# A change to a kernel

A Trainium2 kernel in raw Bass for eight cores. Each change is traced through the code before it is run; then its result is given, and at the end why.

## The inputs

From the reference program:

~~~python
kernel_name = 'mk_flamingo_gated_d4_seqx_r8_5a6b1c'
~~~

The reference program's inputs, by name, type and shape, before any split over the cores:

~~~text
x: float32 [8, 56, 256]
ctx_2048: float32 [8, 1500, 256]
mask_BxS2_ik0: int32 [8, 1500]
mask_BxS2_bf1: bool [8, 1500]
g_xattn: float32 [4]
g_ffn: float32 [4]
L0_xattn_Wq: float32 [256, 256]
L0_xattn_bq: float32 [256]
L0_xattn_Wk: float32 [256, 256]
L0_xattn_bk: float32 [256]
L0_xattn_Wv: float32 [256, 256]
L0_xattn_bv: float32 [256]
L0_xattn_Wo: float32 [256, 256]
L0_xattn_bo: float32 [256]
L0_xattn_ln_gamma: float32 [256]
L0_xattn_ln_beta: float32 [256]
L0_xattn_residual_scale: float32 []
L0_ffn_w_gate_router: float32 [8, 256]
L0_ffn_w_gate_proj: float32 [8, 96, 256]
L0_ffn_w_up_proj: float32 [8, 96, 256]
L0_ffn_w_down_proj: float32 [8, 256, 96]
L1_xattn_Wq: float32 [256, 256]
L1_xattn_Wk: float32 [256, 64]
L1_xattn_Wv: float32 [256, 64]
L1_xattn_Wo: float32 [256, 256]
L1_ffn_gate_w: float32 [32, 256]
L1_ffn_Wg: float32 [32, 96, 256]
L1_ffn_Wu: float32 [32, 96, 256]
L1_ffn_Wd: float32 [32, 256, 96]
L2_xattn_Wq: float32 [256, 256]
L2_xattn_Wg: float32 [256, 256]
L2_xattn_bg: float32 [256]
L2_xattn_Wkv: float32 [512, 256]
L2_xattn_Wo: float32 [256, 256]
L2_ffn_W_router: float32 [256, 8]
L2_ffn_We_gate: float32 [8, 256, 176]
L2_ffn_We_up: float32 [8, 256, 176]
L2_ffn_We_down: float32 [8, 176, 256]
L2_ffn_Ws_gate: float32 [256, 352]
L2_ffn_Ws_up: float32 [256, 352]
L2_ffn_Ws_down: float32 [352, 256]
L3_xattn_Wq: float32 [256, 256]
L3_xattn_bq: float32 [256]
L3_xattn_Wkv: float32 [256, 512]
L3_xattn_bkv: float32 [512]
L3_xattn_Wp: float32 [256, 256]
L3_xattn_bp: float32 [256]
L3_ffn_wa: float32 [256, 16]
L3_ffn_rg: float32 [16, 256, 128]
L3_ffn_rgb: float32 [16, 128]
L3_ffn_rw1: float32 [16, 256, 128]
L3_ffn_rb1: float32 [16, 128]
L3_ffn_rw2: float32 [16, 128, 256]
L3_ffn_rb2: float32 [16, 256]
L3_ffn_sg: float32 [2, 256, 128]
L3_ffn_sgb: float32 [2, 128]
L3_ffn_sw1: float32 [2, 256, 128]
L3_ffn_sb1: float32 [2, 128]
L3_ffn_sw2: float32 [2, 128, 256]
L3_ffn_sb2: float32 [2, 256]
~~~

## The kernel

This version passes the check below. Parts that the changes do not touch are left out, as marked.

~~~python
import math
import numpy as np
import concourse.bass as bass
from concourse import mybir
from contextlib import ExitStack
FP32 = mybir.dt.float32
BF16 = mybir.dt.bfloat16
U32 = mybir.dt.uint32
I32 = mybir.dt.int32
U8 = mybir.dt.uint8
U16 = mybir.dt.uint16
ALU = mybir.AluOpType
ACT = mybir.ActivationFunctionType
X_AXIS = mybir.AxisListType.X
XY_AXES = mybir.AxisListType.XY
N_CORES = 8
B, S, D = 8, 56, 256
TP = 64
P2 = 2 * TP
T = 1500
KP, KN = 125, 12
KC = 500
H, HD = 16, 16
KT = D // 128
EPS_LN = 1e-5
ROUND = 12582912.0
BANK = 512
def wait(engine, semaphore, value):
    if value > 0:
        engine.wait_ge(semaphore, value)
# ... lines 31 to 35 left out
    def sb(self, name, shape, dt=FP32):
        return (self.region or self.kept).enter_context(self.nc.sbuf_tensor(name, shape, dt))
    def sem(self, name):
        return self.kept.enter_context(self.nc.semaphore(name))
    def link(self, instruction):
        self.dve_steps += 1
        instruction.then_inc(self.dve_step, 1)
        self.nc.vector.wait_ge(self.dve_step, self.dve_steps)
# ... lines 44 to 49 left out
        self.P, self.name, self.stack = P, name, ExitStack()
    def sb(self, name, shape, dt=FP32):
        return self.stack.enter_context(self.P.nc.sbuf_tensor(f"{self.name}_{name}", shape, dt))
# ... lines 53 to 56 left out
        self.P = P
        P.x, P.xn = P.sb("x", [P2, D]), P.sb("xn", [P2, D])
        P.xnT = P.sb("xnT", [128, KT, P2])
        P.norm_stats, P.norm_mean_var = P.sb("norm_stats", [P2, 6]), P.sb("norm_mean_var", [P2, 2])
        P.norm_var_eps, P.norm_sd, P.norm_rstd = P.sb("norm_var_eps", [P2, 1]), P.sb("norm_sd", [P2, 1]), P.sb("norm_rstd", [P2, 1])
        P.ident, P.pair_sum = P.sb("ident", [128, 128]), P.sb("pair_sum", [128, 128])
        P.ident16 = P.sb("ident16", [128, 128], BF16)
        P.consts = P.sb("consts", [128, 4 + 32 + 2 + 1])
        P.head_mask, P.iota, P.half_mask, P.row3 = P.consts[:, 0:4], P.consts[:, 4:36], P.consts[:, 36:38], P.consts[:, 38:39]
        P.table_trials = P.sb("table_trials", [1, 32])
        self.raw = P.sb("raw_gates", [128, 9])
        P.gates = P.sb("gates", [128, 9])
        P.x_loaded, P.consts_loaded = P.sem("x_loaded"), P.sem("consts_loaded")
        P.ident16_ready, P.gates_done = P.sem("ident16_ready"), P.sem("gates_done")
        P.ctx_loaded = P.sem("ctx_loaded")
        P.x_done, P.dve_step = P.sem("x_done"), P.sem("dve_step")
        P.norm_var, P.norm_std, P.norm_xn = P.sem("norm_var"), P.sem("norm_std"), P.sem("norm_xn")
        P.norm_turned, P.xnT_ready = P.sem("norm_turned"), P.sem("xnT_ready")
    def sync(self, sp):
        P = self.P
# ... lines 77 to 83 left out
        P = self.P
# ... lines 85 to 87 left out
        P, nc = self.P, self.P.nc
# ... lines 89 to 97 left out
        self.P, self.n = P, stage + 1
        self.turned = [P.ps[:, 7 - c, 0:P2] for c in range(KT)]
    def vector(self, dve):
        P, nc, n = self.P, self.P.nc, self.n
# ... lines 102 to 114 left out
        P, nc, n = self.P, self.P.nc, self.n
# ... lines 116 to 120 left out
        P, nc, n = self.P, self.P.nc, self.n
# ... lines 122 to 124 left out
        P, nc, n = self.P, self.P.nc, self.n
# ... lines 126 to 135 left out
        self.P, self.early_pairs = P, early_pairs
        P.weights = self
        self.early = [self.slot(r) for r in range(self.SHARED)]
        self.late = list(self.early)
        P.w_loaded = [P.sem(f"w_loaded{r}") for r in range(self.EARLY_RING)]
        P.up_done, P.down_done = P.sem("up_done"), P.sem("down_done")
    def slot(self, r):
        sb = self.P.sb
# ... lines 144 to 148 left out
        self.keys, self.x3 = keys, x3
# ... lines 150 to 162 left out
        P = self.P
# ... lines 164 to 178 left out
class Ffn:
    UP_BANKS, LEAD = (0, 1, 7, 5), 2
    UP_RING = len(UP_BANKS)
    def __init__(self, P, k, first, E, n, F, routing, per, biased=False):
        self.P, self.k, self.first, self.E, self.n, self.F = P, k, first, E, n, F
# ... lines 184 to 186 left out
        sb = lambda name, shape, dt=FP32: P.sb(f"f{k}_{name}", shape, dt)
# ... lines 188 to 208 left out
        self.turn_ps = [P.ps[0:F, 2 + b, 0:P2] for b in range(2)]
# ... lines 210 to 212 left out
        P, k = self.P, self.k
# ... lines 214 to 218 left out
        P, nc, F, k = self.P, self.P.nc, self.F, self.k
# ... lines 220 to 268 left out
        P, nc, F, k = self.P, self.P.nc, self.F, self.k
# ... lines 270 to 295 left out
        P, nc, E, k, link = self.P, self.P.nc, self.E, self.k, self.P.link
# ... lines 297 to 313 left out
    def route(self, dve):
        P, nc, E, k, link = self.P, self.P.nc, self.E, self.k, self.P.link
# ... lines 316 to 363 left out
        by_copy = self.w_blk[:].rearrange("p (i t) -> p i t", t=2)
# ... lines 365 to 370 left out
class Xattn0:
    HH, HQ, VW, NB, RING = 8, 4, 32, 4, 3
    def __init__(self, P):
        self.P = P
        self.norm = Norm(P, 0)
        sb, sem = lambda name, *a: P.sb("x0_" + name, *a), lambda name: P.sem("x0_" + name)
# ... lines 377 to 385 left out
        self.score_done, self.clip_done, self.exp_done, self.pv_done = sem("score_done"), sem("clip_done"), sem("exp_done"), sem("pv_done")
        self.num_done, self.den_done, self.taken, self.o_done = sem("num_done"), sem("den_done"), sem("taken"), sem("o_done")
        self.var_ready, self.std_ready = sem("var_ready"), sem("std_ready")
        self.score_ps = [P.ps[:, 3 + 2 * p:5 + 2 * p, :] for p in range(2)]
        self.out_ps = P.ps[:, 7, :]
    N_LOADS = 11
    def allocate(self):
        P = self.P
# ... lines 394 to 399 left out
        self.num, self.den, self.rden, self.unit = (s.sb(n, [128, self.NB * S]) for n in ("num", "den", "rden", "unit"))
        self.oT = s.sb("oT", [128, self.NB, TP])
# ... lines 402 to 416 left out
        last = u - self.RING
# ... lines 418 to 421 left out
    def tensor(self, pe, next_layer):
        P, nc = self.P, self.P.nc
# ... lines 424 to 451 left out
        def weigh(n):
            pe.wait_ge(self.exp_done, n + 1)
            for head in range(H):
                g, k = head % self.NB, head // self.NB
                h, r, a = head // self.HH, head // self.HQ % 2, head % self.HQ
                last = nc.tensor.matmul(self.out_ps[self.VW * g:self.VW * (g + 1), k * S:(k + 1) * S], self.v[:, n, head, :],
                                        self.probs[n % 2][:, r, h * self.HQ + a, :], start=(n == 0), stop=(n == KN - 1),
                                        skip_group_check=True)
# ... lines 460 to 481 left out
        P, nc = self.P, self.P.nc
# ... lines 483 to 488 left out
        P, nc = self.P, self.P.nc
# ... lines 490 to 499 left out
        P, nc = self.P, self.P.nc
# ... lines 501 to 524 left out
    def vector(self, dve, keys, next_layer):
        P, nc, link = self.P, self.P.nc, self.P.link
# ... lines 527 to 541 left out
        for n in range(KN):
            dve.wait_ge(self.score_done, n + 1)
            wait(dve, self.exp_done, n - 1)
            nc.vector.tensor_scalar(self.clipped[n % 2][:].rearrange("p h a q -> p h (a q)"), self.score_ps[n % 2][0:KP, :, 0:self.HH * S], -200.0, 200.0,
                                    ALU.max, ALU.min).then_inc(self.clip_done, 1)
        dve.wait_ge(self.pv_done, KN)
        nc.vector.tensor_copy(self.num[:], self.out_ps[:, 0:self.NB * S]).then_inc(self.num_done, 1)
# ... lines 549 to 555 left out
        nc.vector.tensor_tensor(self.oT[:, :, 0:S], self.num[:].rearrange("p (k q) -> p k q", q=S),
                                self.unit[:].rearrange("p (k q) -> p k q", q=S), ALU.mult).then_inc(self.taken, 1)
# ... lines 558 to 563 left out
        nc.vector.tensor_scalar(self.var_eps[:], self.mean_var[:, 1:2], EPS_LN, None, ALU.add).then_inc(self.var_ready, 1)
# ... lines 565 to 569 left out
        nc.vector.scalar_tensor_tensor(P.x[:], delta[:], P.gates[:, 0:1], P.x[:], ALU.mult, ALU.add).then_inc(P.x_done, 1)
class Xattn1:
    G, HG, GD, VW, MASKED, HIDDEN = 4, 4, 64, 32, -2.0 ** 100, -80.0
    PAIRS = 8
# ... lines 574 to 576 left out
    def __init__(self, P):
        self.P = P
        self.norm = Norm(P, 2)
        sb, sem = lambda name, *a: P.sb("x1_" + name, *a), lambda name: P.sem("x1_" + name)
# ... lines 581 to 589 left out
        self.first_done, self.max_done, self.pick_cleared, self.pick_ready = sem("first_done"), sem("max_done"), sem("pick_cleared"), sem("pick_ready")
        self.shift_done, self.shifted = sem("shift_done"), sem("shifted")
        self.score_done, self.exp_done, self.pv_done = sem("score_done"), sem("exp_done"), sem("pv_done")
        self.num_done, self.den_done, self.out_taken, self.o_done = sem("num_done"), sem("den_done"), sem("out_taken"), sem("o_done")
        self.shift_ps, self.out_ps, self.den_ps = P.ps[:, 6, 0:2 * P2], P.ps[:, 7, 0:self.WQ], P.ps[:, 7, 256:256 + self.WQ]
# ... lines 595 to 597 left out
        P = self.P
        s = Scratch(P, "x1")
        self.qx, self.qx_shifted = s.sb("qx", [128, self.HG * TP]), s.sb("qx_shifted", [128, self.HG * TP])
        self.largest, self.pick = s.sb("largest", [P2, 2, self.THIRDS, self.G]), s.sb("pick", [P2, 2, 128])
        self.probs = [s.sb(f"probs{p}", [KP, self.G, self.WQ]) for p in range(2)]
        self.num, self.rden = s.sb("num", [128, self.WQ]), s.sb("rden", [128, self.WQ])
        self.oT = s.sb("oT", [128, self.HG, TP])
# ... lines 605 to 613 left out
    def project(self, pe, c3):
        P, nc = self.P, self.P.nc
# ... lines 616 to 618 left out
        keys = slice(c3 * KC, (c3 + 1) * KC)
        for c in range(KT):
            nc.tensor.matmul(P.ps[:, 1 + c3, 0:KC], self.wk[:, c, :], P.ctxT[:, c, keys], start=(c == 0), stop=False)
        nc.tensor.matmul(P.ps[:, 1 + c3, 0:KC], self.k_pick[:], self.k_rows[:, keys], start=False, stop=True).then_inc(self.proj_done, 1)
    def take_projection(self, act, c3):
        P, nc = self.P, self.P.nc
        act.wait_ge(self.proj_done, c3 + 1)
        nc.scalar.activation(self.kx[:, c3 * KC:(c3 + 1) * KC], P.ps[:, 1 + c3, 0:KC], ACT.Copy).then_inc(self.proj_taken, 1)
    def vector_mask(self, dve):
        nc, link = self.P.nc, self.P.link
# ... lines 629 to 631 left out
        nc.vector.tensor_scalar(self.ebias[:], self.escale[:], -1.0, -self.HIDDEN, ALU.add, ALU.mult).then_inc(self.mask_ready, 1)
# ... lines 633 to 637 left out
    def gpsimd_pick(self, pool):
        nc = self.P.nc
        pool.wait_ge(self.P.x_done, 2)
        nc.gpsimd.memset(self.pick[:], 0.0).then_inc(self.pick_cleared, 1)
# ... lines 642 to 648 left out
    def tensor(self, pe):
        P, nc = self.P, self.P.nc
# ... lines 651 to 657 left out
        for u in range(2 * self.THIRDS * self.G):
            g, c3, t = u % self.G, u // self.G % self.THIRDS, u // self.G // self.THIRDS
            rows = slice(g * 32, (g + 1) * 32)
            if u % 2 == 0:
                wait(pe, self.max_done, u // 2 - 3)
            nc.tensor.matmul(self.bank(u), self.qx[rows, t * P2:(t + 1) * P2], self.kx[rows, c3 * KC:(c3 + 1) * KC], start=True, stop=True).then_inc(self.first_done, 1)
        pe.wait_ge(self.pick_ready, 1)
# ... lines 665 to 669 left out
        def scores(u):
            n, half = divmod(u, 2)
            wait(pe, self.exp_done, u - 2)
# ... lines 673 to 677 left out
            last.then_inc(self.score_done, 1)
        def weigh(n):
            pe.wait_ge(self.exp_done, 2 * n + 2)
# ... lines 681 to 683 left out
            last.then_inc(self.pv_done, 1)
# ... lines 685 to 694 left out
        nc.tensor.matmul(self.den_ps, self.den_pick[:], self.num[:], start=True, stop=True, skip_group_check=True).then_inc(self.den_done, 1)
        pe.wait_ge(self.out_taken, 1)
# ... lines 697 to 700 left out
    def scalar(self, act):
        P, nc = self.P, self.P.nc
        self.norm.scalar(act, ACT.Exp)
        act.wait_ge(self.mask_ready, 1)
        for u in range(2 * KN):
            n, half = divmod(u, 2)
            act.wait_ge(self.score_done, u + 1)
            wait(act, self.pv_done, n - 1)
            nc.scalar.activation(self.probs[n % 2][:, 2 * half:2 * half + 2, :], P.ps[0:KP, 2 * (u % 3):2 * (u % 3) + 2, 0:self.WQ], ACT.Exp,
                                 bias=self.ebias[:, n:n + 1], scale=self.escale[:, n:n + 1]).then_inc(self.exp_done, 1)
    def vector(self, dve):
        P, nc, link = self.P, self.P.nc, self.P.link
# ... lines 713 to 716 left out
        nc.vector.scalar_tensor_tensor(self.qx[:], P.ps[:, 5, 0:self.HG * TP], 0.25, self.q_rows[:], ALU.mult, ALU.add).then_inc(self.q_taken, 1)
        dve.wait_ge(self.pick_cleared, 2)
        for v in range(self.THIRDS * self.G):
            g, c3, t = 2 * v % self.G, 2 * v // self.G % self.THIRDS, 2 * v // self.G // self.THIRDS
            dve.wait_ge(self.first_done, 2 * v + 2)
            nc.vector.tensor_reduce(self.largest[:, t, c3, g:g + 2], P.ps[:, 2 * (v % 4):2 * (v % 4) + 2, 0:KC], X_AXIS, ALU.max).then_inc(self.max_done, 1)
        dve.wait_ge(self.max_done, self.THIRDS * self.G)
        nc.vector.tensor_reduce(self.picked(HD + 3), self.largest[:].rearrange("p t c g -> p t g c"), X_AXIS, ALU.max, negate=True).then_inc(self.pick_ready, 1)
        dve.wait_ge(self.q_taken, 1)
        dve.wait_ge(self.shift_done, 1)
        nc.vector.tensor_tensor(self.qx_shifted[:], self.qx[:], self.shift_ps, ALU.add).then_inc(self.shifted, 1)
        dve.wait_ge(self.pv_done, KN)
        nc.vector.tensor_copy(self.num[:], self.out_ps).then_inc(self.num_done, 1)
        dve.wait_ge(self.den_done, 1)
        link(nc.vector.reciprocal(self.rden[:], self.den_ps))
        nc.vector.tensor_tensor(self.oT[:, :, 0:S], self.num[:].rearrange("p (a q) -> p a q", q=S), self.rden[:].rearrange("p (a q) -> p a q", q=S),
                                ALU.mult).then_inc(self.out_taken, 1)
        dve.wait_ge(self.o_done, 1)
        nc.vector.scalar_tensor_tensor(P.x[:], P.ps[:, 0, 0:D], P.gates[:, 1:2], P.x[:], ALU.mult, ALU.add).then_inc(P.x_done, 1)
class Xattn2:
    RING = 3
    N_LOADS = 6
    def __init__(self, P):
        self.P = P
        self.norm = Norm(P, 4)
        sb, sem = lambda name, *a: P.sb("x2_" + name, *a), lambda name: P.sem("x2_" + name)
# ... lines 743 to 746 left out
        self.kv_done, self.low_done, self.relu_done, self.exp_done = (sem(n) for n in ("kv_done", "low_done", "relu_done", "exp_done"))
# ... lines 748 to 752 left out
        self.out_ps = P.ps[:, 5, 0:4 * TP].rearrange("p (h w t) -> p h w t", h=2, w=2)
    def allocate(self):
        P = self.P
        s = Scratch(P, "x2")
        self.fq, self.lq, self.eq, self.gateT, self.oT = (s.sb(n, [128, 2, TP]) for n in ("fq", "lq", "eq", "gateT", "oT"))
# ... lines 758 to 760 left out
        self.rden = s.sb("rden", [128, 2, TP])
# ... lines 762 to 768 left out
    def tensor(self, pe):
        P, nc = self.P, self.P.nc
        pe.wait_ge(P.x_done, 5)
        pe.wait_ge(self.loaded, 16 * self.N_LOADS)
        def project(n):
            wait(pe, self.v_done, n - 1)
            wait(pe, self.low_done, n - 1)
# ... lines 776 to 810 left out
    def scalar(self, act):
        P, nc = self.P, self.P.nc
# ... lines 813 to 815 left out
        nc.scalar.activation(self.eq[:], self.lq[:], ACT.Exp).then_inc(self.q_exp, 1)
        for n in range(KN):
            r = n % self.RING
            act.wait_ge(self.kv_done, n + 1)
            wait(act, self.fk_done, n - 2)
            nc.scalar.activation(self.pos[r][:], self.k_ps[n % 2], ACT.Relu).then_inc(self.relu_done, 1)
            act.wait_ge(self.low_done, n + 1)
            nc.scalar.activation(self.ek[r][:], self.low[r][:], ACT.Exp).then_inc(self.exp_done, 1)
# ... lines 824 to 828 left out
    def vector(self, dve):
        P, nc, link = self.P, self.P.nc, self.P.link
# ... lines 831 to 837 left out
        nc.vector.tensor_tensor(self.fq[:], self.fq[:], self.eq[:], ALU.add).then_inc(self.fq_ready, 1)
        def features(n):
            r = n % self.RING
            dve.wait_ge(self.relu_done, n + 1)
            dve.wait_ge(self.exp_done, n + 1)
            wait(dve, self.sum_done, n - 2)
            nc.vector.tensor_tensor(self.fk[r][:], self.pos[r][:], self.ek[r][:], ALU.add).then_inc(self.fk_done, 1)
        for n in range(KN):
            r = n % self.RING
            dve.wait_ge(self.kv_done, n + 1)
            wait(dve, self.sum_done, n - 2)
            nc.vector.tensor_copy(self.vx[r][:, :, 0:128], self.v_ps[n % 2].rearrange("p (h d) -> p h d", h=2)).then_inc(self.v_done, 1)
            wait(dve, self.exp_done, n - 2)
# ... lines 851 to 866 left out
        nc.vector.tensor_tensor(self.oT[:], self.rden[:], self.gateT[:], ALU.mult).then_inc(self.out_read, 1)
        dve.wait_ge(self.o_done, 1)
        nc.vector.scalar_tensor_tensor(P.x[:], P.ps[:, 0, 0:D], P.gates[:, 2:3], P.x[:], ALU.mult, ALU.add).then_inc(P.x_done, 1)
class Queries3:
    PAIRS = H // 2
    ROWS = 3 * 2 * HD
    N_LOADS = 3
    def __init__(self, P):
        self.P = P
        self.norm = Norm(P, 6)
        sb, sem = lambda name, *a: P.sb("q3_" + name, *a), lambda name: P.sem("q3_" + name)
        self.wq, self.bq, self.pair_mask = sb("wq", [128, KT, D]), sb("bq", [128, D]), sb("pair_mask", [self.ROWS, P2])
        self.loaded = sem("loaded")
        self.q_done, self.parts_done, self.turned, self.qS_ready = sem("q_done"), sem("parts_done"), sem("turned"), sem("qS_ready")
        self.q_ps, self.turn_ps = P.ps[:, 3, 0:D], P.ps[0:self.ROWS, 5, :].bitcast(BF16)
    def allocate(self):
        P = self.P
        sb = lambda name, *a: P.sb("q3_" + name, *a)
# ... lines 885 to 894 left out
        P, nc = self.P, self.P.nc
# ... lines 896 to 900 left out
    def turn(self, pe):
        P, nc = self.P, self.P.nc
        pe.wait_ge(self.parts_done, 1)
        pe.wait_ge(P.ident16_ready, 1)
        turned = self.turn_ps.rearrange("p (n t) -> p n t", t=TP)
# ... lines 906 to 908 left out
        last.then_inc(self.turned, 1)
    def scalar(self, act):
        self.norm.scalar(act, ACT.Exp)
    def vector(self, dve):
        P, nc, link = self.P, self.P.nc, self.P.link
# ... lines 914 to 930 left out
        dve.wait_ge(self.turned, 1)
        nc.vector.tensor_tensor(self.qS[:], self.turn_ps.rearrange("p (n t) -> p n t", t=P2),
                                self.pair_mask[:].unsqueeze(1).broadcast_to([self.ROWS, self.PAIRS, P2]), ALU.mult).then_inc(self.qS_ready, 1)
class Keys3:
    TILES = 6
    SLABS = B * KN // TILES
# ... lines 937 to 941 left out
    def __init__(self, P, queries):
# ... lines 943 to 954 left out
        self.part1_done, self.part2_done, self.stored = sem("part1_done"), sem("part2_done"), [sem(f"stored{x}") for x in range(3)]
# ... lines 956 to 979 left out
    def sync(self, sp, first_keys):
        def load(s):
            r = s % self.CTX_RING
            wait(sp, self.kv_done, self.TILES * (s - self.CTX_RING + 1))
# ... lines 984 to 1001 left out
    def tensor(self, pe):
        P, nc = self.P, self.P.nc
        def turn(s):
            pe.wait_ge(self.khat_done, s + 1)
            for h in range(2):
                wait(pe, self.part0_done, 2 * (s - 1) + h + 1)
                wait(pe, self.rest_done, 2 * (s - 1) + h + 1)
# ... lines 1009 to 1015 left out
        for s in range(self.SLABS):
            pe.wait_ge(self.ctx_in[s % self.CTX_RING], 16 * (s // self.CTX_RING + 1))
            for j in range(self.TILES):
                t = s * self.TILES + j
                wait(pe, self.kv_taken, t - self.RING + 1)
                bank = self.kv_ps[t % self.RING]
                for c in range(KT):
                    nc.tensor.matmul(bank, self.ctx[s % self.CTX_RING][:, c, j * KP:(j + 1) * KP], self.wkv[:, c, :], start=(c == 0), stop=False,
                                     skip_group_check=True)
                nc.tensor.matmul(bank[:, D:2 * D], self.one_rows[:], self.b_rows[:], start=False, stop=True, skip_group_check=True).then_inc(self.kv_done, 1)
# ... lines 1026 to 1039 left out
    def scalar(self, act):
        P, nc = self.P, self.P.nc
        def first_part(s, h):
            act.wait_ge(self.turn_done, 2 * s + h + 1)
            wait(act, self.stored[0], 16 * s)
            nc.scalar.activation(self.part[0][:, h], self.turn_ps[h], ACT.Copy).then_inc(self.part0_done, 1)
        def second_part(s, h):
            act.wait_ge(self.rest_done, 2 * s + h + 1)
            wait(act, self.stored[1], 16 * s)
            nc.scalar.activation(self.part[1][:, h], self.rest[h][:], ACT.Copy).then_inc(self.part1_done, 1)
        for s in range(self.SLABS):
            for j in range(self.TILES):
                t = s * self.TILES + j
                act.wait_ge(self.kv_done, t + 1)
                if j == 0:
                    wait(act, self.steps_done, s - 1)
# ... lines 1056 to 1070 left out
    def gpsimd(self, pool):
        P, nc = self.P, self.P.nc
        def last_part(s):
            for h in range(2):
                pool.wait_ge(self.part1_done, 2 * s + h + 1)
                wait(pool, self.stored[2], 16 * s)
                nc.gpsimd.tensor_tensor(self.part[2][:, h], self.rest[h][:], self.part[1][:, h], ALU.subtract).then_inc(self.part2_done, 1)
        for s in range(self.SLABS):
            pool.wait_ge(self.steps_done, s + 1)
            steps = self.heads(self.steps[s % 2][:])
            nc.gpsimd.tensor_tensor(steps, steps, self.wide(self.scale[s % 2]), ALU.mult).then_inc(self.khat_done, 1)
# ... lines 1082 to 1085 left out
    def vector_bias(self, dve):
# ... lines 1087 to 1091 left out
        for x in range(3):
            link(nc.vector.tensor_copy(part, rest))
            if x == 0:
                link(nc.vector.tensor_scalar(rows, part, P.ident[:, x:x + 1], None, ALU.mult))
            else:
                link(nc.vector.scalar_tensor_tensor(rows, part, P.ident[:, x:x + 1], rows, ALU.mult, ALU.add))
# ... lines 1098 to 1100 left out
    def vector(self, dve):
# ... lines 1102 to 1104 left out
        def rest(s):
            for h in range(2):
                dve.wait_ge(self.part0_done, 2 * s + h + 1)
                wait(dve, self.part2_done, 2 * (s - 1) + h + 1)
                nc.vector.tensor_tensor(self.rest[h][:], self.turn_ps[h], self.part[0][:, h], ALU.subtract).then_inc(self.rest_done, 1)
        for s in range(self.SLABS):
            r = s % 2
            dve.wait_ge(self.kv_taken, self.TILES * (s + 1))
            k, steps = self.k[r], self.steps[r]
            wait(dve, self.khat_done, s - 1)
            link(nc.vector.tensor_tensor(k[:], k[:], self.bkv[0:KP, 0:D].unsqueeze(1).broadcast_to([KP, self.TILES, D]), ALU.add))
            link(nc.vector.tensor_reduce(self.scale[r][:], self.heads(k[:]), X_AXIS, ALU.max, apply_absolute_value=True))
            link(nc.vector.tensor_scalar(self.scale[r][:], self.scale[r][:], 1.0 / 127.0, 1e-8, ALU.mult, ALU.max))
            link(nc.vector.reciprocal(self.inv[r][:], self.scale[r][:]))
            wait(dve, self.turn_done, 2 * (s - 1))
            link(nc.vector.tensor_tensor(self.heads(steps[:]), self.heads(k[:]), self.wide(self.inv[r]), ALU.mult))
            nc.vector.tensor_scalar(steps[:], steps[:], ROUND, -ROUND, ALU.add, ALU.add).then_inc(self.steps_done, 1)
            if s + 1 >= self.LAG:
                rest(s + 1 - self.LAG)
            link(nc.vector.tensor_reduce(self.row[:], self.v32[:, s * self.TILES:(s + 1) * self.TILES, :].rearrange("p n d -> p d n"), X_AXIS, ALU.max,
                                         apply_absolute_value=True))
            link(nc.vector.tensor_tensor(self.vmax[:], self.vmax[:], self.row[:], ALU.max))
        nc.vector.tensor_copy(self.row[:, 0:1], self.vmax[:, 0:1]).then_inc(self.vmax_turned, 1)
        for s in range(self.SLABS + 1 - self.LAG, self.SLABS):
            rest(s)
        dve.wait_ge(self.vmax_turned, 2)
        link(nc.vector.tensor_reduce(self.v_scale[:], self.vscale_ps[:, 0:2 * KP].rearrange("p (h t) -> p h t", h=2), X_AXIS, ALU.max))
        link(nc.vector.tensor_scalar(self.v_scale[:], self.v_scale[:], 1.0 / 127.0, 1e-8, ALU.mult, ALU.max))
        link(nc.vector.reciprocal(self.vinv[:], self.v_scale[:]))
        for h in range(2):
            last = nc.vector.tensor_scalar(self.vdiag[:, h, :], P.ident[:], self.vinv[:, h:h + 1], None, ALU.mult)
        last.then_inc(self.diag_done, 1)
        dve.wait_ge(self.row_done, 1)
        nc.vector.tensor_copy(self.row[:], self.vscale_ps[0:KP, 256:256 + D]).then_inc(self.row_ready, 1)
class Xattn3:
# ... lines 1140 to 1148 stand in the diff
    ROWS = 3 * 2 * HD
    def __init__(self, P, queries, keys):
        self.P, self.queries, self.keys = P, queries, keys
        sb, sem = lambda name, *a: P.sb("x3_" + name, *a), lambda name: P.sem("x3_" + name)
        self.wp, self.bp = sb("wp", [128, KT, D]), sb("bp", [128, D])
        self.loaded = sem("loaded")
# ... lines 1155 to 1168 stand in the diff
    def allocate(self):
        P, keys = self.P, self.keys
        s = Scratch(P, "x3")
        width = self.SLOT * self.CHUNK
        keys_ring = s.sb("kS", [128, self.K_SLOTS * width], BF16)
        self.kS = [keys_ring[0:self.ROWS, r * width:(r + 1) * width] for r in range(self.K_SLOTS)]
        last_first = (self.PAIRS - 1) * self.NC // self.SLOT % self.K_SLOTS
        free = self.K_SLOTS - self.NC // self.SLOT
# ... lines 1177 to 1185 stand in the diff
        self.delta = P.acc
        s.free()
    def early_loads(self, sp):
        dram = self.P.dram
        sp.dma_start(self.wp[:], dram["x3_wp"].rearrange("(c p) n -> p c n", p=128)).then_inc(self.loaded, 16)
        sp.dma_start(self.bp[:], dram["x3_bp"]).then_inc(self.loaded, 16)
    N_LOADS = 2
    def first_bank(self, g, k):
        return self.P.ps[:, 2 * (g % 2 if g < self.NC else 0) + k, 0:KC]
    def sync(self, sp):
        for x in range(3):
            sp.wait_ge(self.keys.stored[x], 16 * self.keys.SLABS)
        sp.wait_ge(self.keys.row_ready, 1)
        for u in range(self.FIRST_SLOTS, self.PAIRS * self.NC // self.SLOT):
            wait(sp, self.score_done, self.SLOT * (u - self.K_SLOTS + 1))
            self.load(sp, u)
    def load(self, sp, u):
        r = u % self.K_SLOTS
        p, c = divmod(u * self.SLOT, self.NC)
        for x in range(3):
            sp.dma_start(self.kS[r][x * 2 * HD:(x + 1) * 2 * HD, :],
                         self.keys.kT_dram[x, p * 2 * HD:(p + 1) * 2 * HD, c * self.CHUNK:(c + self.SLOT) * self.CHUNK]).then_inc(self.k_loaded[r], 16)
    def sync_first(self, sp):
        sp.wait_ge(self.keys.kv_done, B * KN)
        sp.wait_ge(self.keys.steps_done, self.keys.SLABS)
        needed = -(-self.FIRST_SLOTS * self.SLOT * self.CHUNK // self.keys.ROWS)
        for x in range(3):
            sp.wait_ge(self.keys.stored[x], 16 * needed)
        for u in range(self.FIRST_SLOTS):
            self.load(sp, u)
    def tensor(self, pe):
# ... lines 1217 to 1219 left out
        pe.wait_ge(self.keys.row_ready, 1)
        def scores(bank, g, k):
            slot, at = self.kS[g // self.SLOT % self.K_SLOTS], g % self.SLOT * self.CHUNK + k * KC
            return nc.tensor.matmul(bank, self.queries.qS[:, g // self.NC, :], slot[:, at:at + KC], start=True, stop=True)
        def first(g, k):
            u = g // self.SLOT
            if g % self.SLOT == 0 and k == 0:
                pe.wait_ge(self.k_loaded[u % self.K_SLOTS], 48 * (u // self.K_SLOTS + 1))
            wait(pe, self.max_done, 2 * g + k - (3 if g <= self.NC else 1))
            scores(self.first_bank(g, k), g, k).then_inc(self.first_done, 1)
        def second(g):
            wait(pe, self.exp_done, g - 1)
            if g == 0:
                pe.wait_ge(self.max_done, 2 * self.NC)
            for k in range(2):
                last = scores(self.score_ps[g % 2][:, k, :], g, k)
# ... lines 1236 to 1255 stand in the diff
                first(g, k)
            if g >= self.AHEAD - 2:
                second(g - self.AHEAD + 2)
        for g in range(chunks):
            turn(g)
            if g + self.AHEAD < chunks:
                first(g + self.AHEAD, 0)
            if g + 2 < chunks:
                second(g + 2)
            if g >= 1:
# ... lines 1266 to 1282 stand in the diff
            for t in range(2):
                last = nc.tensor.matmul(P.ps[t * TP:(t + 1) * TP, 2, 0:D], self.oT[:, h, :], self.wp[:, h, :], start=(h == 0), stop=(h == 1))
        last.then_inc(self.o_done, 1)
    def scalar(self, act):
        P, nc = self.P, self.P.nc
        def exponential(g):
            p, c = divmod(g, self.NC)
            if c == 0:
# ... lines 1291 to 1304 stand in the diff
    def gpsimd(self, pool):
        P, nc = self.P, self.P.nc
        pool.wait_ge(self.keys.row_ready, 1)
        for g in range(self.PAIRS * self.NC):
            p, c = divmod(g, self.NC)
            wait(pool, self.v8_done, g - 1)
# ... lines 1311 to 1316 stand in the diff
            p, c = divmod(g, self.NC)
            for k in range(2):
                dve.wait_ge(self.first_done, 2 * g + k + 1)
                nc.vector.tensor_reduce(self.largest[:, p % 2, 2 * c + k:2 * c + k + 1], self.first_bank(g, k), X_AXIS, ALU.max).then_inc(self.max_done, 1)
            if c == self.NC - 1:
                dve.wait_ge(self.max_done, 2 * g + 2)
                link(nc.vector.tensor_reduce(self.m[:], self.largest[:, p % 2, :], X_AXIS, ALU.max, negate=True))
                link(nc.vector.tensor_tensor(self.m[:], self.m[:], self.queries.pair_scale[:, p:p + 1], ALU.mult))
                wait(dve, self.exp_done, self.NC * (p - 1))
                nc.vector.tensor_scalar(self.bias[:, p % 2:p % 2 + 1], self.m[:], math.log(255.0), None, ALU.add).then_inc(self.bias_ready, 1)
        def copied(g):
# ... lines 1328 to 1335 stand in the diff
        chunks = self.PAIRS * self.NC
        dve.wait_ge(self.keys.row_ready, 1)
        for g in range(self.AHEAD):
# ... lines 1339 to 1347 stand in the diff
                first(g + self.AHEAD)
        link(nc.vector.tensor_reduce(self.den[:], self.sums[:], X_AXIS, ALU.add))
# ... lines 1350 to 1372 stand in the diff
def build_program(nc, dram, out):
    P = Program(nc, dram, out)
    with P.kept:
        P.ps = P.kept.enter_context(nc.psum_tensor("banks", [128, 8, BANK], FP32))
        setup = Setup(P)
        f0 = Ffn(P, 0, 0, 8, 8, 96, "softmax_of_top", 1)
        f1 = Ffn(P, 1, 4, 32, 32, 96, "top8", 1)
        f2 = Ffn(P, 2, 20, 8, 20, 88, "softmax", 2)
        f3 = Ffn(P, 3, 30, 16, 18, 128, "sigmoid", 1, biased=True)
        weights = Weights(P, f3.first)
        queries = Queries3(P)
        keys = Keys3(P, queries)
        x3 = Xattn3(P, queries, keys)
        with ExitStack() as P.region:
# ... lines 1387 to 1393 left out
        with ExitStack() as P.region:
            keys.allocate_values()
            queries.allocate()
            x3.allocate_maxima()
            keys.allocate()
            x3.allocate()
            weights.allocate_late(keys, x3)
        P.region = None
        stored = P.sem("stored")
        with nc.Block() as block:
            @block.sync
            def _(sp):
# ... lines 1406 to 1408 left out
                keys.early_loads(sp)
# ... lines 1410 to 1413 left out
                keys.sync(sp, x3.sync_first)
# ... lines 1415 to 1417 left out
                sp.dma_start(out, P.x[0:S, :]).then_inc(stored, 16)
# ... lines 1419 to 1565 left out
~~~

## The check

Each version is built for the chip and then run in the instruction-level simulator with its race detector on. The run must end, and the outputs must be finite and agree with the reference within bounds. A version can fail by a data race, a semaphore race, a deadlock, NaN or inf, wrong values, a read of memory that it has not written, or a refusal by the build. The simulator fills memory that was never written with NaN and refuses most reads of bytes that still belong to an earlier tile.

## Change 1, to the kernel above

~~~diff
--- before.py
+++ after.py
@@ -1140,9 +1140,10 @@
     PAIRS = H // 2
     CHUNK = 1000
     NC = B * T // CHUNK
-    TILES = CHUNK // KP
+    TILES, SPARE = CHUNK // KP, 128 - KP
     AHEAD = NC + 2
-    V_AHEAD = 3
+    GROUPS, HALF = 4, PAIRS // 2
+    V_AHEAD, BY_SCALAR, BY_VECTOR = 3, 3, 4
     K_SLOTS, SLOT = 9, 2
     FIRST_SLOTS = 4
     EARLY_FREE = PAIRS * NC - NC + SLOT
@@ -1155,14 +1156,16 @@
         self.v_scaled, self.v8_done = sem("v_scaled"), sem("v8_done")
         self.k_loaded = [sem(f"k_loaded{r}") for r in range(self.K_SLOTS)]
         self.first_done, self.max_done, self.bias_ready = sem("first_done"), sem("max_done"), sem("bias_ready")
-        self.score_done, self.exp_done = sem("score_done"), sem("exp_done")
+        self.score_done, self.exp_done, self.spare_clear = sem("score_done"), sem("exp_done"), sem("spare_clear")
+        self.pick_ready, self.sums_taken, self.added = sem("pick_ready"), sem("sums_taken"), sem("added")
         self.turn_done, self.copied, self.pv_done = sem("turn_done"), sem("copied"), sem("pv_done")
         self.out_taken, self.out_turned, self.o_ready, self.o_turned, self.oT_ready, self.o_done = (
             sem(n) for n in ("out_taken", "out_turned", "o_ready", "o_turned", "oT_ready", "o_done"))
         self.score_ps = [P.ps[:, 2 + 2 * r:4 + 2 * r, 0:KC] for r in range(2)]
-        self.turn_ps = P.ps[0:KP, 6, :].bitcast(BF16).rearrange("p (n t) -> p n t", t=P2)
+        self.turn_ps = P.ps[:, 6, :].bitcast(BF16).rearrange("p (n t) -> p n t", t=P2)
         self.turned_steps = P.ps[0:KP, 6, :].bitcast(U16).rearrange("p (n a t) -> p n a t", a=2, t=TP)
-        self.out_ps = P.ps[:, 7, 0:4 * 2 * S].rearrange("p (b t) -> p b t", b=4)
+        self.sums_ps = P.ps[:, 7, 0:self.HALF * 2 * S].rearrange("p (b t) -> p b t", b=self.HALF)
+        self.out_ps = P.ps[:, 0, 0:2 * 2 * S].rearrange("p (h t) -> p h t", h=2)
     def allocate_maxima(self):
         sb = lambda name, *a: self.P.sb("x3_" + name, *a)
         self.largest, self.bias, self.m = sb("largest", [P2, 2, 2 * self.NC]), sb("bias", [P2, 2]), sb("m", [P2, 1])
@@ -1177,9 +1180,10 @@
         self.early_free = keys_ring[:, (last_first - free) * width:(last_first + 1) * width].bitcast(FP32)
         self.v8 = keys.values[0:KP].bitcast(BF16).rearrange("p (n h x d) -> p n h x d", h=self.PAIRS, x=2, d=2 * HD)[:, :, :, 0, :]
         self.v_steps = [s.sb(f"v_steps{r}", [KP, self.TILES, 2 * HD]) for r in range(2)]
-        self.steps = [s.sb(f"steps{r}", [P2, self.CHUNK], U16) for r in range(2)]
+        self.steps = [s.sb(f"steps{r}", [P2, self.CHUNK + self.SPARE], U16) for r in range(2)]
         self.r8T = [s.sb(f"r8T{r}", [KP, self.TILES, 2, S], BF16) for r in range(2)]
-        self.out, self.o = s.sb("out", [P2, 4, 128]), s.sb("o", [P2, 2, D])
+        self.out, self.o = s.sb("out", [P2, 2, 128]), s.sb("o", [P2, 2, 128])
+        self.sums_by_group, self.pick = s.sb("sums_by_group", [P2, 2, self.HALF, 2 * S]), s.sb("pick", [P2, 2 * HD])
         self.sums, self.den = s.sb("sums", [P2, self.PAIRS, self.NC]), s.sb("den", [P2, self.PAIRS])
         self.rden = s.sb("rden", [P2, self.PAIRS, 2])
         self.o_half, self.oT = s.sb("o_half", [128, 2, TP]), s.sb("oT", [128, 2, TP])
@@ -1236,20 +1240,30 @@
             last.then_inc(self.score_done, 1)
         def turn(g):
             pe.wait_ge(self.exp_done, g + 1)
+            pe.wait_ge(self.spare_clear, 2)
             wait(pe, self.copied, g)
             bits = self.steps[g % 2][:].bitcast(BF16)
             for i in range(self.TILES):
-                last = nc.tensor.transpose(self.turn_ps[:, i, :], bits[:, i * KP:(i + 1) * KP], P.ident16[:])
+                last = nc.tensor.transpose(self.turn_ps[:, i, :], bits[:, i * KP:i * KP + 128], P.ident16[:])
             last.then_inc(self.turn_done, 1)
         def weigh(g):
             p, c = divmod(g, self.NC)
             pe.wait_ge(self.v8_done, g + 1)
             pe.wait_ge(self.copied, g + 1)
+            if g == self.HALF * self.NC:
+                pe.wait_ge(self.sums_taken, 1)
             for i in range(self.TILES):
-                row = (p % 2 * 2 + i % 2) * 2 * HD
-                last = nc.tensor.matmul(self.out_ps[row:row + 2 * HD, p // 2], self.v8[:, c * self.TILES + i, p, :], self.r8T[g % 2][:, i].rearrange("p a t -> p (a t)"),
-                                        start=(c == 0 and i < 2), stop=(c == self.NC - 1 and i >= self.TILES - 2), skip_group_check=True)
+                row = i % self.GROUPS * 2 * HD
+                last = nc.tensor.matmul(self.sums_ps[row:row + 2 * HD, p % self.HALF], self.v8[:, c * self.TILES + i, p, :], self.r8T[g % 2][:, i].rearrange("p a t -> p (a t)"),
+                                        start=(c == 0 and i < self.GROUPS), stop=(c == self.NC - 1 and i >= self.TILES - self.GROUPS), skip_group_check=True)
             last.then_inc(self.pv_done, 1)
+        def add_groups(h):
+            pe.wait_ge(self.sums_taken, h + 1)
+            pe.wait_ge(self.pick_ready, 1)
+            for b in range(self.HALF):
+                last = nc.tensor.matmul(self.out_ps[b * 2 * HD:(b + 1) * 2 * HD, h], self.pick[:], self.sums_by_group[:, h, b], start=(h == 0), stop=True,
+                                        skip_group_check=True)
+            last.then_inc(self.added, 1)
         chunks = self.PAIRS * self.NC
         for g in range(self.AHEAD):
             for k in range(2):
@@ -1266,17 +1280,20 @@
                 weigh(g - 1)
             if g + self.AHEAD < chunks:
                 first(g + self.AHEAD, 1)
+            if g == chunks - self.NC // 2:
+                pe.wait_ge(self.max_done, 2 * chunks)
+                add_groups(0)
         weigh(chunks - 1)
+        add_groups(1)
         pe.wait_ge(self.out_taken, 1)
-        turned = P.ps[:, 0, 0:4 * 128].rearrange("p (b d) -> p b d", b=4)
-        for b in range(4):
-            last = nc.tensor.transpose(turned[:, b, :], self.out[:, b, :], P.ident[:])
+        turned = P.ps[:, 3, 0:2 * 128].rearrange("p (h d) -> p h d", h=2)
+        for h in range(2):
+            last = nc.tensor.transpose(turned[:, h, :], self.out[:, h, :], P.ident[:])
         last.then_inc(self.out_turned, 1)
         pe.wait_ge(self.o_ready, 1)
         back = P.ps[:, 1, 0:2 * 128].rearrange("p (h t) -> p h t", h=2)
         for h in range(2):
-            for j in range(2):
-                last = nc.tensor.matmul(back[:, h, :], self.o[:, j, h * 128:(h + 1) * 128], P.ident[:], start=(j == 0), stop=(j == 1))
+            last = nc.tensor.transpose(back[:, h, :], self.o[:, h, :], P.ident[:])
         last.then_inc(self.o_turned, 1)
         pe.wait_ge(self.oT_ready, 1)
         for h in range(2):
@@ -1291,14 +1308,14 @@
                 act.wait_ge(self.bias_ready, p + 1)
             act.wait_ge(self.score_done, g + 1)
             wait(act, self.turn_done, g - 1)
-            nc.scalar.activation(self.steps[g % 2][:].rearrange("p (k n) -> p k n", k=2), self.score_ps[g % 2], ACT.Exp, bias=self.bias[:, p % 2:p % 2 + 1],
+            nc.scalar.activation(self.steps[g % 2][:, 0:self.CHUNK].rearrange("p (k n) -> p k n", k=2), self.score_ps[g % 2], ACT.Exp, bias=self.bias[:, p % 2:p % 2 + 1],
                                  scale=self.queries.pair_scale[:, p:p + 1], accum_out=self.sums[:, p, c:c + 1]).then_inc(self.exp_done, 1)
         chunks = self.PAIRS * self.NC
         exponential(0)
         for g in range(chunks):
             if g + 1 < chunks:
                 exponential(g + 1)
-            if g % 2 == 0:
+            if g % self.BY_SCALAR == 0:
                 act.wait_ge(self.turn_done, g + 1)
                 wait(act, self.pv_done, g - 1)
                 nc.scalar.activation(self.r8T[g % 2][:], self.turned_steps[:, :, :, 0:S], ACT.Copy).then_inc(self.copied, 1)
@@ -1311,6 +1328,10 @@
             nc.gpsimd.tensor_tensor(self.v_steps[g % 2][:], self.keys.v32[:, c * self.TILES:(c + 1) * self.TILES, p * 2 * HD:(p + 1) * 2 * HD],
                                     self.keys.row[:, p * 2 * HD:(p + 1) * 2 * HD].unsqueeze(1).broadcast_to([KP, self.TILES, 2 * HD]), ALU.mult)\
                 .then_inc(self.v_scaled, 1)
+            if g % self.BY_VECTOR != 0:
+                pool.wait_ge(self.v_scaled, g + 1)
+                nc.gpsimd.tensor_scalar(self.v8[:, c * self.TILES:(c + 1) * self.TILES, p, :], self.v_steps[g % 2][:], ROUND, -ROUND, ALU.add, ALU.add)\
+                    .then_inc(self.v8_done, 1)
     def vector(self, dve):
         P, nc, link = self.P, self.P.nc, self.P.link
         def first(g):
@@ -1328,8 +1349,13 @@
             dve.wait_ge(self.turn_done, g + 1)
             wait(dve, self.pv_done, g - 1)
             nc.vector.tensor_copy(self.r8T[g % 2][:], self.turned_steps[:, :, :, 0:S]).then_inc(self.copied, 1)
+        def taken(h):
+            dve.wait_ge(self.pv_done, (h + 1) * self.HALF * self.NC)
+            nc.vector.tensor_copy(self.sums_by_group[:, h], self.sums_ps).then_inc(self.sums_taken, 1)
         def rounded_values(g):
             p, c = divmod(g, self.NC)
+            if g % self.BY_VECTOR != 0:
+                return
             dve.wait_ge(self.v_scaled, g + 1)
             nc.vector.tensor_scalar(self.v8[:, c * self.TILES:(c + 1) * self.TILES, p, :], self.v_steps[g % 2][:], ROUND, -ROUND, ALU.add, ALU.add)\
                 .then_inc(self.v8_done, 1)
@@ -1339,9 +1365,15 @@
             first(g)
             if self.AHEAD - 2 - self.V_AHEAD <= g < self.AHEAD - 2:
                 rounded_values(g - self.AHEAD + 2 + self.V_AHEAD)
+        dve.wait_ge(self.keys.part2_done, 2 * self.keys.SLABS)
+        nc.vector.tensor_reduce(self.pick[:], P.ident[:].rearrange("p (j d) -> p d j", d=2 * HD), X_AXIS, ALU.add).then_inc(self.pick_ready, 1)
+        for r in range(2):
+            nc.vector.memset(self.steps[r][:, self.CHUNK:], 0).then_inc(self.spare_clear, 1)
         for g in range(chunks):
-            if g % 2 == 1:
+            if g % self.BY_SCALAR != 0:
                 copied(g)
+            if g == self.HALF * self.NC:
+                taken(0)
             if g + self.V_AHEAD < chunks:
                 rounded_values(g + self.V_AHEAD)
             if g + self.AHEAD < chunks:
@@ -1350,23 +1382,20 @@
         link(nc.vector.reciprocal(self.den[:], self.den[:]))
         for t in range(2):
             link(nc.vector.tensor_scalar(self.rden[:, :, t], self.den[:], P.half_mask[:, t:t + 1], None, ALU.mult))
-        dve.wait_ge(self.pv_done, chunks)
-        by_copy = self.out[:].rearrange("p b (a t) -> p b a t", a=2)
+        by_copy = self.out[:].rearrange("p h (a t) -> p h a t", a=2)
         nc.vector.memset(by_copy[:, :, :, S:], 0.0)
-        nc.vector.tensor_copy(by_copy[:, :, :, 0:S], self.out_ps.rearrange("p b (a t) -> p b a t", a=2)).then_inc(self.out_taken, 1)
+        taken(1)
+        dve.wait_ge(self.added, 2)
+        for h in range(2):
+            last = nc.vector.tensor_scalar(by_copy[:, h, :, 0:S], self.out_ps[:, h].rearrange("p (a t) -> p a t", a=2), self.keys.v_scale[:, h:h + 1], None, ALU.mult)
+        last.then_inc(self.out_taken, 1)
         dve.wait_ge(self.out_turned, 1)
-        turned = P.ps[:, 0, 0:4 * 128].rearrange("p (n j t e) -> p n j t e", j=2, t=2, e=HD)
-        for j in range(2):
-            last = nc.vector.tensor_tensor(self.o[:, j].rearrange("p (n t e) -> p n t e", t=2, e=HD), turned[:, :, j],
-                                           self.rden[:].unsqueeze(3).broadcast_to([P2, self.PAIRS, 2, HD]), ALU.mult)
-        last.then_inc(self.o_ready, 1)
+        nc.vector.tensor_tensor(self.o[:].rearrange("p h (n e) -> p (h n) e", e=HD), P.ps[:, 3, 0:2 * 128].rearrange("p (n e) -> p n e", e=HD),
+                                self.rden[:].rearrange("p n t -> p (n t)").unsqueeze(2).broadcast_to([P2, H, HD]), ALU.mult).then_inc(self.o_ready, 1)
         dve.wait_ge(self.o_turned, 1)
         back = P.ps[:, 1, 0:2 * 128].rearrange("p (h t) -> p h t", h=2)
-        for h in range(2):
-            link(nc.vector.tensor_scalar(self.o_half[:, h], back[:, h, 0:TP], self.keys.v_scale[:, h:h + 1], None, ALU.mult))
-        for h in range(2):
-            last = nc.vector.scalar_tensor_tensor(self.oT[:, h], back[:, h, TP:], self.keys.v_scale[:, h:h + 1], self.o_half[:, h], ALU.mult, ALU.add)
-        last.then_inc(self.oT_ready, 1)
+        link(nc.vector.tensor_copy(self.o_half[:], back[:, :, 0:TP]))
+        nc.vector.tensor_tensor(self.oT[:], self.o_half[:], back[:, :, TP:], ALU.add).then_inc(self.oT_ready, 1)
         dve.wait_ge(self.o_done, 1)
         link(nc.vector.tensor_tensor(self.delta[:], P.ps[:, 2, 0:D], self.bp[:], ALU.add))
         nc.vector.scalar_tensor_tensor(P.x[:], self.delta[:], P.gates[:, 3:4], P.x[:], ALU.mult, ALU.add).then_inc(P.x_done, 1)
~~~

### Trace

1. Hunks in order.
- Constants: `SPARE` = 3, `GROUPS` = 4, `HALF` = 4, `BY_SCALAR` = 3, `BY_VECTOR` = 4.
- Init: new semaphores `spare_clear`, `pick_ready`, `sums_taken`, `added`. `turn_ps` takes 128 partitions of bank 6. `sums_ps` is in bank 7, `out_ps` in bank 0.
- Allocation: `steps` is 1003 wide, `out` and `o` shrink, `sums_by_group` and `pick` are new.
- PE: `turn` reads 128 columns, `weigh` uses four row groups, `add_groups` is new, and the tail transposes change.
- ACT: output is sliced to 1000, and copies run when g % 3 == 0.
- Pool: it now rounds into `v8` when g % 4 != 0 and increments `v8_done`.
- DVE: `taken`, `pick` and the spare memsets are new; it rounds only when g % 4 == 0; the output tail changes.

2. Does the widened transpose stay inside `steps`? The last tile reads from 7*125 = 875 to 1003, and the width is 1003. Output is 8*128 bf16 = 2048 bytes, one bank. Columns 1000 to 1002 come from `memset(self.steps[r][:, self.CHUNK:], 0)`, twice incrementing `spare_clear`, and `pe.wait_ge(self.spare_clear, 2)` stands before any transpose. The ACT writes 0:1000 only, so the bytes are disjoint. The unit-step, even-length output meets the PSUM pairing rule.

3. Do the four groups accumulate correctly? For c == 0, i = 0..3 each start one quadrant of bank 7. A start clears that quadrant's bits for the whole bank. The earlier pairs' columns are already complete by then, and their data stays. Tiles 4..7 add. Size is 4*112*4 = 1792 bytes, within a bank.

4. Is bank 7 reused safely at p = 4? `weigh(48)` waits `sums_taken` >= 1. DVE at g = 48 runs `taken(0)`, which waits `pv_done` >= 48. PE issues `weigh(47)` in trip 48, after `first(60, 0)`, which needs `max_done` >= 119. DVE supplied 120 with `first(59)` in trip 47. `copied(47)` is DVE's, as 47 % 3 = 2, and precedes `taken(0)`. There is no cycle here.

5. Can bank 0 collide? `first_bank` uses banks 0 and 1 once g >= 12. The last `first(95)` is issued in PE trip 83. `add_groups(0)` comes at g = 90 after `max_done` >= 192. For h = 0 the start clears each quadrant once. For h = 1, whose columns have clear bits, the matmul overwrites. The later transposes go to banks 3 and 1, after `out_taken`, by which time all scores have been consumed. This place holds.

6. `copied` is incremented by ACT and DVE. Both wait `turn_done` >= g + 1, and `turn(g)` waits `copied` >= g. With g % 3 == 0 on ACT and the remainder on DVE, the increments remain serialized by PE.

7. Does the same hold for `v8_done`? It too now has two incrementers. Pool's trip g opens with `wait(pool, self.v8_done, g - 1)`, scales into `self.v_steps[g % 2]`, increments `v_scaled`, and for g % 4 != 0 waits only for `v_scaled` >= g + 1 before rounding and incrementing `v8_done`. Nothing between the scaling and that rounding waits for DVE's rounding of an earlier g.

8. Pool's trips by hand.
- g = 0: wait value -1 is skipped; scale into `v_steps[0]`; `v_scaled` = 1; the rounding is DVE's.
- g = 1: wait value 0 is skipped; scale into `v_steps[1]`; round; `v8_done` can become 1 through Pool alone.
- g = 2: waits `v8_done` >= 1, meant to say that chunk 0 was rounded. Pool's chunk 1 increment meets it. It then writes `v_steps[0]`.
- g = 3: waits >= 2, met by Pool's chunks 1 and 2; its rounding gives 3.
- g = 4: waits >= 3, met; it writes `v_steps[0]` again.
- g = 5: waits >= 4, and only here is DVE's increment needed.

9. When does DVE read chunk 0? NC is 8*1500/1000 = 12 and AHEAD is 14. The condition `self.AHEAD - 2 - self.V_AHEAD <= g` first holds at g = 9. So `rounded_values(0)` comes after `first(0)` to `first(9)`, twenty reductions depending on PE scores. Pool starts from `row_ready` with no such work. DVE's only guard on the read is `dve.wait_ge(self.v_scaled, 1)`, which Pool's chunk 0 meets. Nothing orders DVE's read of `v_steps[0]` against Pool's writes for chunks 2 and 4. With this timing the buffer already holds later data.

10. Does it recur in the middle? At g = 5 `v8_done` >= 4 lets Pool round 5 before DVE rounds 4. The counts of chunks 0, 1, 2, 3 and 5 make 5. Pool's g = 6 wait of 5 is then met and `v_steps[0]` is overwritten under DVE's chunk 4 read. PE's `weigh(4)` wait of 5 is equally ambiguous, so it can read `v8` for chunk 4 too early. The last DVE chunk, 92, has the same shape with 93 and 94.

11. Remaining places. `pick` sums the identity's four 32-column blocks, giving the group sum; `pick_ready` guards it. `add_groups(h)` waits `sums_taken` >= h + 1, which `taken(h)` raises, so the `sums_by_group` halves are ordered. Pool's rounding touches SBUF only. The space total cannot be formed; net growth is about 1.7 KB. The tail's `o_half` copy is linked before its use.

12. Weighing: the fault is the shared `v8_done` count. It has two faces, an ambiguous wait (a semaphore race) and unordered accesses to `v_steps` (a data race). DVE's conflicting read of `v_steps[0]` occurs before its own late `v8_done` increment, so the data race should be met first; a semaphore race report is the close alternative, with wrong values behind both. The forecast is failure by data race.

Verdict before the run: it fails with a data race (chance of passing: 4 in 100).

### Result

The version failed with a data race.

~~~text
RaceCondition: Single-core race (core 0)
READ(x3_v_steps0) without proper synchronization with prior op WRITE(x3_v_steps0) which is Pool instruction #69, but this READ is only synchronized with Pool instructions through #62.
Prior Instruction I-8559 :  PL TensorTensor wait:S[x3_v8_done]>=3 out=[dt.float32@x3_v_steps0_set:[[256, 125], [1, 256]]] in=[dt.float32@values_set+8192:[[24576, 125], [256, 8], [1, 32]], dt.float32@k3_row_set:[[256, 125], [0, 8], [1, 32]]] op=AluOpType.mult  update:S[x3_v_scaled]++1
Current Instruction I-7657 : DVE TensorScalarPtr wait:S[x3_v_scaled]>=1 out=[dt.bfloat16@values_set:[[49152, 125], [512, 8], [1, 32]]] in=[dt.float32@x3_v_steps0_set:[[256, 125], [1, 256]], 12582912, -12582912] op0=AluOpType.add reverse0=False op1=AluOpType.add reverse1=False apply_transpose=False is_tensor_scalar_addr=False is_scalar_tensor_tensor=False is_tensor_tensor_scan=False negate_second_output=False  update:S[x3_v8_done]++1
~~~

## Trying a fix

Step 8 found this fault. The prior write, waiting `x3_v8_done` >= 3, is Pool's g = 4: offset 8192 is tile 32. The current read, waiting `x3_v_scaled` >= 1, is DVE's chunk 0. Increments must follow chunk order, which also cures step 10's `weigh`.

~~~diff
--- before.py
+++ after.py
@@ -1331,4 +1331,5 @@
             if g % self.BY_VECTOR != 0:
                 pool.wait_ge(self.v_scaled, g + 1)
+                pool.wait_ge(self.v8_done, g)
                 nc.gpsimd.tensor_scalar(self.v8[:, c * self.TILES:(c + 1) * self.TILES, p, :], self.v_steps[g % 2][:], ROUND, -ROUND, ALU.add, ALU.add)\
                     .then_inc(self.v8_done, 1)
@@ -1358,4 +1359,5 @@
                 return
             dve.wait_ge(self.v_scaled, g + 1)
+            wait(dve, self.v8_done, g)
             nc.vector.tensor_scalar(self.v8[:, c * self.TILES:(c + 1) * self.TILES, p, :], self.v_steps[g % 2][:], ROUND, -ROUND, ALU.add, ALU.add)\
                 .then_inc(self.v8_done, 1)
~~~

Chunk g can add to `v8_done` only after chunks 0 to g - 1 have added, so Pool's wait for g - 1 and PE's for g + 1 name definite chunks again. Pool now stalls before rounding chunk 1 until DVE's g = 9, but that part of DVE needs only PE scores, so no cycle appears. No space is added. The main risk is a fault in the new output tail or in reused scratch that the first race hid. Chance of passing: 85 in 100.

The patched version passed the check.

The pass confirms that chunk-ordered increments cure the reported fault; the patched version was not run on a chip. The try was wrong that `weigh` needed a cure: other waits already kept it from reading `v8` too early, as told below. The gain is kept, but Pool can no longer round chunk 1 before DVE rounds chunk 0, nor chunk 5 before chunk 4. That overlap is given up. DVE's new wait adds no ordering: Pool scales chunk g only after it has issued its rounding of chunk g - 1, and each of its cores works in order, so `v_scaled` >= g + 1 already covers that rounding. No run tested either wait alone.

## Why change 1 failed

A summed count does not say which engine added it. Before the change only DVE incremented `v8_done`, in chunk order, so `wait(pool, self.v8_done, g - 1)` meant that chunk g - 2 had been read out of `v_steps[g % 2]`.

A chip would be harmed: the engines run in parallel and synchronise only through semaphores, so DVE could round chunk 2's or 4's values as chunk 0's (not run).

The trace in hindsight. The forecast of a data race was right. Steps 8 and 9 decided it, and both hold.

Three steps have false parts. Steps 4 and 5 used 12 where `AHEAD` is 14.
- Step 4: "after `first(60, 0)`, which needs `max_done` >= 119" should be `first(62, 0)` and 123. "DVE supplied 120 with `first(59)`" should be 124 with `first(61)`. Its no-cycle conclusion stands.
- Step 5: "issued in PE trip 83" should be trip 81.

- Step 10: the claim that `weigh(4)` can read `v8` for chunk 4 too early is false. The count of 5 alone does not name chunk 4, but PE issues `weigh(4)` in trip 5 after `turn(5)`, which waits `copied` >= 5. The fifth copy is DVE's `copied(4)` in its trip 4, after its `rounded_values(4)` in trip 1. What the step says of `v_steps` stands.

No run reported the semaphore race left open in step 12.

To carry over. When a change makes a second engine increment a semaphore that used to have one producer, count at each wait how many increments the two engines can supply without the one that follows the guarded access, and check whether that meets the wait before that access is done, with no other wait ordering that access.
